# A change to a kernel

A Trainium2 kernel in raw Bass. Each change is traced through the code before it is run; then its result is given, and at the end why.

## The inputs

From the reference program:

~~~python
kernel_name = 'mk_seq_preln_d1_jaxref_r8_2d3d94'
_drawn_inputs = setup_inputs
def setup_inputs(seed: int=0):
    np.random.seed(seed)
    _w = jnp.asarray
    def _L0_attn_setup():
        import jax, jax.numpy as jnp
        import numpy as np
        N_HEADS = 16
        ROPE_BASE = 10000.0
        def _rope_tables(seq_len, d_head, dtype):
            inv_freq = 1.0 / ROPE_BASE ** (jnp.arange(0, d_head, 2, dtype=jnp.float32) / d_head)
            t = jnp.arange(seq_len, dtype=jnp.float32)
            freqs = t[:, None] * inv_freq[None, :]
            return (jnp.cos(freqs).astype(dtype), jnp.sin(freqs).astype(dtype))
        def _apply_rope(x, cos, sin):
            half = x.shape[-1] // 2
            x1, x2 = (x[..., :half], x[..., half:])
            return jnp.concatenate([x1 * cos - x2 * sin, x2 * cos + x1 * sin], axis=-1)
        key = jax.random.key(seed)
        k1, k2, k3 = jax.random.split(key, 3)
        d_model = 128
        x = jax.random.normal(k1, (2, 256, d_model), dtype=jnp.float32)
        w_qkv = jax.random.normal(k2, (d_model, 3 * d_model), dtype=jnp.float32) * d_model ** (-0.5)
        w_out = jax.random.normal(k3, (d_model, d_model), dtype=jnp.float32) * d_model ** (-0.5)
        return {'x': x, 'w_qkv': w_qkv, 'w_out': w_out}
    _L0_attn_in = _L0_attn_setup()
    def _L0_ffn_setup():
        import jax, jax.numpy as jnp
        import numpy as np
        B, S, D = (8, 512, 128)
        E, R, K = (6, 16, 2)
        key = jax.random.key(seed)
        ks = jax.random.split(key, 9)
        sc = 0.02
        return {'x': jax.random.normal(ks[0], (B, S, D), jnp.float32), 'base_W': jax.random.normal(ks[1], (D, D), jnp.float32) * sc, 'base_b': jax.random.normal(ks[2], (D,), jnp.float32) * sc, 'shared_A': jax.random.normal(ks[3], (R, D), jnp.float32) * sc, 'shared_B': jax.random.normal(ks[4], (D, R), jnp.float32) * sc, 'routed_A': jax.random.normal(ks[5], (E, R, D), jnp.float32) * sc, 'routed_B': jax.random.normal(ks[6], (E, D, R), jnp.float32) * sc, 'router_W': jax.random.normal(ks[7], (E, D), jnp.float32) * sc, 'router_b': jax.random.normal(ks[8], (E,), jnp.float32) * sc}
    _L0_ffn_in = _L0_ffn_setup()
    _d = {'L0_attn_x': _L0_attn_in['x'], 'L0_attn_w_qkv': _L0_attn_in['w_qkv'], 'L0_attn_w_out': _L0_attn_in['w_out'], 'L0_ffn_base_W': _L0_ffn_in['base_W'], 'L0_ffn_base_b': _L0_ffn_in['base_b'], 'L0_ffn_shared_A': _L0_ffn_in['shared_A'], 'L0_ffn_shared_B': _L0_ffn_in['shared_B'], 'L0_ffn_routed_A': _L0_ffn_in['routed_A'], 'L0_ffn_routed_B': _L0_ffn_in['routed_B'], 'L0_ffn_router_W': _L0_ffn_in['router_W'], 'L0_ffn_router_b': _L0_ffn_in['router_b']}
    _x0 = _d['L0_attn_x']
    _d['L0_attn_x'] = jax.random.normal(jax.random.fold_in(jax.random.key(seed), 1), (1, 2048, 128), dtype=_x0.dtype)
    del _x0
    return _d
def setup_inputs(seed=0):
    import zlib
    import numpy as np
    out = dict(_drawn_inputs(seed))
    spreads = {}
    factors = {'L0_ffn_base_b': 2.956,
     'L0_ffn_shared_A': 3.329,
     'L0_ffn_shared_B': 3.351,
     'L0_ffn_routed_A': 4.586,
     'L0_ffn_routed_B': 4.614,
     'L0_ffn_router_W': 5.675,
     'L0_ffn_router_b': 8.0}
    for name, (base, spread) in spreads.items():
        noise = np.random.default_rng([zlib.crc32(name.encode()), seed]).standard_normal(out[name].shape)
        drawn = base * np.exp(spread * noise) if base else spread * noise
        out[name] = jnp.asarray(drawn.astype(out[name].dtype))
    for name, factor in factors.items():
        out[name] = (out[name] * factor).astype(out[name].dtype)
    return out
~~~

## The kernel

This version passes the check below.

~~~python
from contextlib import ExitStack
import concourse.bass as bass
import numpy as np
from concourse import mybir
F32 = mybir.dt.float32
BF16 = mybir.dt.bfloat16
I32 = mybir.dt.int32
ALU = mybir.AluOpType
ACT = mybir.ActivationFunctionType
AX = mybir.AxisListType
P = 128
S = 2048
D = 128
H = 16
DH = D // H
NP = H // 2
CH = 512
NC = S // CH
TC = CH // P
NT = S // P
GH = 4
NG = H // GH
E, R = 6, 16
RD = R + E * R
SCALE = DH ** -0.5
EPS = 1e-5
BOUND = 60.0
MASKED = -3.0e38
ONE_ONE = float(np.array([0x3F803F80], np.uint32).view(np.float32)[0])
SLOTS = ((0, 0), (0, 1), (1, 0), (1, 1), (0, 2), (2, 0))
SHIFT = 2 * DH * len(SLOTS)
SHIFT_ROWS = 3
ROWS = SHIFT + 2 * SHIFT_ROWS
K_ORDER = sorted((part, slot) for slot, (part, _) in enumerate(SLOTS))
Q_ORDER = sorted((part, slot) for slot, (_, part) in enumerate(SLOTS))
NS = 3
NPB = 7
LAG = 5
def plan():
    units, blocks = [], []
    for c in range(NC):
        for g in range(NG):
            work = [("full", kt) for kt in range(4 * c + 1)] + [("ends", 4 * c + 1), ("mid", 4 * c + 2)]
            for n, (kind, kt) in enumerate(work):
                diagonal = kt >= 4 * c
                mine = []
                for pair in ((0, 1),) if kind == "mid" else ((0,), (1,)):
                    mine.append(len(units))
                    units.append(dict(c=c, g=g, kind=kind, kt=kt, pairs=pair, diagonal=diagonal, block=len(blocks)))
                blocks.append(dict(c=c, g=g, kind=kind, kt=kt, units=mine, first=n == 0,
                                   last=n == len(work) - 1, diagonal=diagonal))
    return units, blocks
UNITS, BLOCKS = plan()
MASKS_THROUGH = [sum(u["diagonal"] for u in UNITS[:n + 1]) for n in range(len(UNITS))]
FIRST_UNIT = [next(n for n, u in enumerate(UNITS) if u["c"] == c) for c in range(NC)]
SECOND_GROUP = [next(n for n, u in enumerate(UNITS) if u["c"] == c and u["g"] == 1) for c in range(NC)]
def blocks_by_unit():
    due = {}
    for b, block in enumerate(BLOCKS):
        at = block["units"][-1] + LAG
        due.setdefault(min(at, FIRST_UNIT[1] - 1) if block["c"] == 0 else at, []).append(b)
    return due
def pieces(unit_kind):
    return {"full": [(0, 0, CH, 0)],
            "ends": [(0, P, CH - P, 0), (2, CH - P, P, CH - P)],
            "mid": [(0, 2 * P, 2 * P, 0)]}[unit_kind]
PROJECT = ("L", "T", "K", "KS", "Q", "QS", "V", "B", "S0", "S1")
NO_PRODUCT = ("L", "S0", "S1", "W")
FEEDS_EARLY = ("KS", "QS")
FINISH = ("N0", "N1", "A", "O", "X", "R", "W", "U", "F")
ROOM = {"T": 1.3, "K": 1.4, "KS": 1.4, "Q": 1.4, "QS": 1.4, "V": 4.5, "B": 1, "S0": 1, "S1": 2.5, "L": 4,
        "N0": 1.6, "N1": 1.6, "A": 1.4, "O": 6.5, "X": 1.4, "R": 4.0, "W": 5.0, "U": 1.6, "F": 7.0}
WARM = {"N0": 3, "A": 4, "O": 3, "X": 22, "R": 3, "U": 26, "F": 3}
WARM_START = 14
FIRST_AT = 4
def schedule():
    jobs = [(name, 0) for name in PROJECT]
    first, at = len(jobs), {}
    at_unit = FIRST_AT
    for c in range(NC):
        begin = FIRST_UNIT[c]
        end = FIRST_UNIT[c + 1] if c + 1 < NC else len(UNITS)
        at_unit = max(at_unit, begin + (LAG + 2 if c else 0))
        ahead = [(name, c + 1) for name in PROJECT] if c + 1 < NC else []
        behind = [(name, c - 1) for name in FINISH] if c else []
        spare = (end - begin) - 14 - sum(ROOM[name] for name, _ in ahead + behind)
        more = max(0.0, spare) / max(1, len(ahead + behind)) if c else 0.0
        for job in ahead + behind:
            at.setdefault(min(int(at_unit), end - 1), []).append(len(jobs))
            at_unit += ROOM[job[0]] + (more if job in behind else 0.0)
            jobs.append(job)
    tail = list(range(len(jobs), len(jobs) + len(FINISH)))
    jobs += [(name, NC - 1) for name in FINISH]
    return jobs, first, at, tail
JOBS, FIRST_JOBS, JOBS_AT, TAIL_JOBS = schedule()
JOB = {job: n for n, job in enumerate(JOBS)}
PRODUCTS = [sum(name not in NO_PRODUCT for name, _ in JOBS[:n + 1]) for n in range(len(JOBS))]
def build(nc, x, w_qkv, rope_c, rope_s, w_out, w_down, w_up, w_base, router_b, ident, head_sum,
          pick_sums, own_rows, lower, future, out):
    x_t = x.rearrange("(n p) d -> p n d", p=P)
    out_t = out.rearrange("(n p) d -> p n d", p=P)
    with ExitStack() as ctx:
        def sb(name, shape, dt=F32):
            return ctx.enter_context(nc.sbuf_tensor(name, shape, dt))
        def sem(name):
            return ctx.enter_context(nc.semaphore(name))
        wqkv = sb("wqkv", [P, 5, D])
        wout = sb("wout", [P, D])
        wdown = sb("wdown", [P, RD + E])
        wup = sb("wup", [RD + 1, D])
        wbase = sb("wbase", [P, D])
        rbias = sb("rbias", [P, E])
        idf = sb("idf", [P, P])
        idb = sb("idb", [P, P], BF16)
        hsum = sb("hsum", [P, H])
        pick = sb("pick", [P, GH * (DH + 1)])
        own = sb("own", [P, 2])
        low = sb("low", [P, E, E])
        fut = sb("fut", [P, P])
        futb = sb("futb", [P, P], BF16)
        cosT = sb("cosT", [P, 2, CH])
        sinT = sb("sinT", [P, 2, CH])
        xs = sb("xs", [P, NT, D])
        kst = sb("kst", [P, H, S], BF16)
        kpair = sb("kpair", [P, NP, CH], BF16)
        qst = sb("qst", [P, NP, S], BF16)
        va = sb("va", [P, NT, H, DH + 1])
        pbuf = sb("pbuf", [P, NPB, 2 * CH])
        oT = sb("oT", [P, 2, NG, CH])
        xn = sb("xn", [P, TC, D])
        xnT = sb("xnT", [P, CH])
        rot = sb("rot", [P, 2, CH])
        rest = sb("rest", [P, 2, CH])
        parts = sb("parts", [P, 2, 3, CH], BF16)
        stats = sb("stats", [P, TC, 6])
        mv = sb("mv", [P, TC, 2])
        var = sb("var", [P, TC])
        rstd = sb("rstd", [P, TC])
        sq = sb("sq", [P, TC])
        absmax = sb("absmax", [P, 2])
        kmax = sb("kmax", [P, 1])
        bnd = sb("bnd", [P, 1])
        bmax = sb("bmax", [1, 1])
        flag = sb("flag", [1, NC], I32)
        rec = sb("rec", [P, 2, H])
        att = sb("att", [P, TC, D])
        low_rank = sb("low_rank", [P, TC, P])
        lg = sb("lg", [P, TC, E])
        small = sb("small", [P, TC])
        chosen = sb("chosen", [P, TC])
        gate = sb("gate", [P, TC, E])
        above = sb("above", [P, TC, E, E])
        ties = sb("ties", [P, TC, E, E])
        rank = sb("rank", [P, TC, E])
        rmax = sb("rmax", [P, TC, H])
        mparts = sb("mparts", [P, TC, 2, SHIFT_ROWS, NP])
        mrest = sb("mrest", [P, TC, H])
        mbf = sb("mbf", [P, TC, H], BF16)
        mrow = sb("mrow", [2 * SHIFT_ROWS * NP, CH], BF16)
        ps = ctx.enter_context(nc.psum_tensor("ps", [P, NS, 2, CH], F32))
        po = ctx.enter_context(nc.psum_tensor("po", [P, CH], F32))
        pm = ctx.enter_context(nc.psum_tensor("pm", [P, CH], F32))
        def bank(n):
            name, c = JOBS[n]
            if c == 0 and name in ("K", "KS", "Q", "QS", "V"):
                at = ("K", "KS", "Q", "QS", "V").index(name)
                return ps[:, at // 2, at % 2, :]
            if n == TAIL_JOBS[1]:
                return ps[:, 0, 0, :]
            if n == TAIL_JOBS[-1]:
                return ps[:, 1, 0, :]
            return pm[:, :]
        def fed(n):
            if JOBS[n][1] == 0 and JOBS[n][0] in ("K", "KS", "Q", "QS", "V"):
                return 2
            if n == TAIL_JOBS[1]:
                return PRODUCTS[n - 1]
            return PRODUCTS[n]
        x_in = [sem(f"x_in{c}") for c in range(NC)]
        rope_in = [sem(f"rope_in{c}") for c in range(NC)]
        ident_in, qkv_in, const_in, ffn_in = sem("ident_in"), sem("qkv_in"), sem("const_in"), sem("ffn_in")
        zeroed = sem("zeroed")
        ones_set = sem("ones_set")
        warm_ready = sem("warm_ready")
        vec = sem("vec")
        parts_ready = sem("parts_ready")
        keys_in = [sem(f"keys_in{c}") for c in range(NC)]
        queries_in = [sem(f"queries_in{c}") for c in range(NC)]
        keys_ready = sem("keys_ready")
        v_ready = sem("v_ready")
        flag_ready = sem("flag_ready")
        job_fed = sem("job_fed")
        job_full = sem("job_full")
        scores_ready = sem("scores_ready")
        exp_ready = sem("exp_ready")
        masked = sem("masked")
        block_done = sem("block_done")
        o_free = sem("o_free")
        logits_ready = sem("logits_ready")
        logits_exp = sem("logits_exp")
        y_ready = sem("y_ready")
        stored = sem("stored")
        max_scores = [sem(f"max_scores{c}") for c in range(NC)]
        max_taken = [sem(f"max_taken{c}") for c in range(NC)]
        max_vec = [sem(f"max_vec{c}") for c in range(NC)]
        max_rows = [sem(f"max_rows{c}") for c in range(NC)]
        max_stacked = [sem(f"max_stacked{c}") for c in range(NC)]
        block = ctx.enter_context(nc.Block())
        def at_flag(engine, c):
            engine.wait_ge(flag_ready, c + 1)
            return engine.value_load(flag[0:1, c:c + 1], min_val=0, max_val=1)
        @block.sync
        def _(sp):
            def load_chunk(c):
                cols = slice(c * CH, (c + 1) * CH)
                sp.dma_start(xs[:, c * TC:(c + 1) * TC, :], x_t[:, c * TC:(c + 1) * TC, :]).then_inc(x_in[c], 16)
                if c == 0:
                    sp.dma_start(idf[:, :], ident).then_inc(ident_in, 16)
                    sp.dma_start(wqkv[:, :, :], w_qkv).then_inc(qkv_in, 16)
                sp.dma_start(cosT[:, c % 2, :], rope_c[:, cols]).then_inc(rope_in[c], 16)
                sp.dma_start(sinT[:, c % 2, :], rope_s[:, cols]).then_inc(rope_in[c], 16)
            def stack(c):
                if c:
                    sp.wait_ge(keys_ready, 2 * c)
                for part, r in K_ORDER:
                    sp.wait_ge(parts_ready, 6 * c + part + 1)
                    sp.dma_start(kpair[2 * r * DH:2 * (r + 1) * DH, :, :], parts[:, 0, part, :]).then_inc(keys_in[c], 16)
                for part, r in Q_ORDER:
                    sp.wait_ge(parts_ready, 6 * c + 3 + part + 1)
                    sp.dma_start(qst[2 * r * DH:2 * (r + 1) * DH, :, c * CH:(c + 1) * CH],
                                 parts[:, 1, part, :]).then_inc(queries_in[c], 16)
            def stack_maxima(c):
                with sp.If(at_flag(sp, c) > 0):
                    sp.wait_ge(max_rows[c], 1)
                    sp.dma_start(qst[SHIFT:SHIFT + 2 * SHIFT_ROWS, :, c * CH:(c + 1) * CH],
                                 mrow[:, :]).then_inc(max_stacked[c], 16)
                    sp.wait_ge(max_stacked[c], 16)
            def store(c):
                sp.wait_ge(y_ready, c + 1)
                sp.dma_start(out_t[:, c * TC:(c + 1) * TC, :], xs[:, c * TC:(c + 1) * TC, :]).then_inc(stored, 16)
            load_chunk(0)
            load_chunk(1)
            for dst, src in ((own, own_rows), (pick, pick_sums), (hsum, head_sum), (fut, future)):
                sp.dma_start(dst[:, :], src).then_inc(const_in, 16)
            sp.dma_start(low[:, :, :], lower).then_inc(const_in, 16)
            stack(0)
            for dst, src in ((wout, w_out), (wdown, w_down), (wup, w_up), (wbase, w_base), (rbias, router_b)):
                sp.dma_start(dst[:, :], src).then_inc(ffn_in, 16)
            stack_maxima(0)
            for c in range(1, NC):
                stack(c)
                if 2 <= c + 1 < NC:
                    load_chunk(c + 1)
                if c >= 2:
                    store(c - 2)
                stack_maxima(c)
            store(NC - 2)
            store(NC - 1)
            sp.wait_ge(stored, 16 * NC)
        @block.gpsimd
        def _(pool):
            nc.gpsimd.memset(qst[SHIFT:ROWS, :, :].bitcast(F32), 0.0).then_inc(zeroed, 1)
            for u, unit in enumerate(UNITS):
                if not unit["diagonal"]:
                    continue
                pool.wait_ge(exp_ready, u + 1)
                buf = pbuf[:, u % NPB, :]
                if unit["kind"] == "mid":
                    edges = [buf.rearrange("p (h q) -> p h q", h=4)[:, :, 0:P]]
                else:
                    heads = buf.rearrange("p (h q) -> p h q", h=2)
                    edges = [heads[:, :, place:place + P] for _, _, _, place in pieces(unit["kind"])]
                for edge in edges:
                    ins = nc.gpsimd.affine_select(out=edge, in_=edge, compare_op=ALU.is_ge, fill=0.0, base=0,
                                                  pattern=[[0, edge.shape[1]], [1, P]], channel_multiplier=-1)
                ins.then_inc(masked, 1)
        @block.scalar
        def _(act):
            for u, unit in enumerate(UNITS):
                act.wait_ge(scores_ready, u + 1)
                if u >= NPB:
                    act.wait_ge(block_done, UNITS[u - NPB]["block"] + 1)
                nc.scalar.activation(pbuf[:, u % NPB, :], ps[:, u % NS, :, :].rearrange("p b q -> p (b q)"),
                                     ACT.Exp, scale=SCALE).then_inc(exp_ready, 1)
                for n in JOBS_AT.get(u, ()):
                    if JOBS[n][0] == "R":
                        act.wait_ge(logits_ready, JOBS[n][1] + 1)
                        nc.scalar.activation(gate[:, :, :], lg[:, :, :], ACT.Exp).then_inc(logits_exp, 1)
            act.wait_ge(logits_ready, NC)
            nc.scalar.activation(gate[:, :, :], lg[:, :, :], ACT.Exp).then_inc(logits_exp, 1)
        @block.vector
        def _(dve):
            steps = [0]
            def then(ins):
                steps[0] += 1
                ins.then_inc(vec, 1)
                dve.wait_ge(vec, steps[0])
            def inverse_sqrt():
                then(nc.vector.tensor_scalar(var[:, :], mv[:, :, 1], EPS, None, ALU.add))
                then(nc.vector.tensor_scalar(rstd[:, :].bitcast(I32), var[:, :].bitcast(I32), -0.5, float(0x5F3759DF),
                                             ALU.mult, ALU.add))
                for _ in range(3):
                    then(nc.vector.tensor_tensor(sq[:, :], rstd[:, :], rstd[:, :], ALU.mult))
                    then(nc.vector.scalar_tensor_tensor(sq[:, :], sq[:, :], -0.5, var[:, :], ALU.mult, ALU.mult))
                    then(nc.vector.scalar_tensor_tensor(rstd[:, :], sq[:, :], 1.5, rstd[:, :], ALU.add, ALU.mult))
            def moments(c):
                for t in range(TC):
                    ins = nc.vector.bn_stats(stats[:, t, :], xs[:, c * TC + t, :])
                then(ins)
                for t in range(TC):
                    ins = nc.vector.bn_aggr(mv[:, t, :], stats[:, t, :])
                then(ins)
            def layernorm(c):
                inverse_sqrt()
                for t in range(TC):
                    ins = nc.vector.tensor_scalar(xn[:, t, :], xs[:, c * TC + t, :], mv[:, t, 0:1], rstd[:, t:t + 1],
                                                  ALU.subtract, ALU.mult)
                then(ins)
            def evacuate(block_index):
                b = BLOCKS[block_index]
                dve.wait_ge(block_done, block_index + 1)
                nc.vector.tensor_copy(oT[:, b["c"] % 2, b["g"], :], po[:, :]).then_inc(o_free, 1)
            def rotate(which, c, product, swapped):
                if not swapped:
                    dve.wait_ge(rope_in[c], 32)
                    then(nc.vector.tensor_tensor(rot[:, which, :], product, cosT[:, c % 2, :], ALU.mult))
                else:
                    then(nc.vector.tensor_tensor(rest[:, which, :], product, sinT[:, c % 2, :], ALU.mult))
                    nc.vector.engine_nop().then_inc(job_fed, 1)
                    then(nc.vector.tensor_tensor(rot[:, which, :], rot[:, which, :], rest[:, which, :], ALU.add))
            def split(which, c):
                if c:
                    dve.wait_ge(keys_in[c - 1], 16 * len(SLOTS))
                    dve.wait_ge(queries_in[c - 1], 16 * len(SLOTS))
                whole, left, part = rot[:, which, :], rest[:, which, :], parts[:, which, :, :]
                done = 6 * c + 3 * which
                nc.vector.tensor_copy(part[:, 0, :], whole).then_inc(parts_ready, 1)
                dve.wait_ge(parts_ready, done + 1)
                then(nc.vector.tensor_tensor(left, whole, part[:, 0, :], ALU.subtract))
                nc.vector.tensor_copy(part[:, 1, :], left).then_inc(parts_ready, 1)
                dve.wait_ge(parts_ready, done + 2)
                nc.vector.tensor_tensor(part[:, 2, :], left, part[:, 1, :], ALU.subtract).then_inc(parts_ready, 1)
            def bound(c):
                then(nc.vector.tensor_reduce(absmax[:, :], rot[:, :, :], AX.X, ALU.max, apply_absolute_value=True))
                if c:
                    then(nc.vector.tensor_tensor(kmax[:, :], kmax[:, :], absmax[:, 0:1], ALU.max))
                else:
                    then(nc.vector.tensor_copy(kmax[:, :], absmax[:, 0:1]))
                then(nc.vector.tensor_tensor(bnd[:, :], absmax[:, 1:2], kmax[:, :], ALU.mult))
            def choose():
                shape = [P, TC, E, E]
                this, other = (gate[:, :, :].unsqueeze(3).broadcast_to(shape), gate[:, :, :].unsqueeze(2).broadcast_to(shape))
                per_token = small[:, :].unsqueeze(2).broadcast_to([P, TC, E])
                then(nc.vector.tensor_tensor(ties[:, :, :, :], other, this, ALU.is_equal))
                nc.vector.tensor_reduce(small[:, :], gate[:, :, :], AX.X, ALU.add)
                then(nc.vector.tensor_tensor(ties[:, :, :, :], ties[:, :, :, :],
                                             low[:, :, :].unsqueeze(1).broadcast_to(shape), ALU.mult))
                then(nc.vector.tensor_tensor(above[:, :, :, :], other, this, ALU.is_gt))
                then(nc.vector.tensor_tensor(above[:, :, :, :], above[:, :, :, :], ties[:, :, :, :], ALU.add))
                then(nc.vector.tensor_reduce(rank[:, :, :], above[:, :, :, :], AX.X, ALU.add))
                then(nc.vector.scalar_tensor_tensor(gate[:, :, :], rank[:, :, :], 1.5, gate[:, :, :], ALU.is_lt, ALU.mult))
                then(nc.vector.tensor_reduce(chosen[:, :], gate[:, :, :], AX.X, ALU.add))
                then(nc.vector.scalar_tensor_tensor(small[:, :], small[:, :], 1e-6, chosen[:, :], ALU.mult, ALU.add))
                then(nc.vector.reciprocal(small[:, :], small[:, :]))
                then(nc.vector.tensor_tensor(gate[:, :, :], gate[:, :, :], per_token, ALU.mult))
            def take(n):
                name, c = JOBS[n]
                if name not in NO_PRODUCT:
                    dve.wait_ge(job_full, PRODUCTS[n])
                tiles = slice(c * TC, (c + 1) * TC)
                product = bank(n)
                by_tile = product.rearrange("p (t d) -> p t d", t=TC)
                if name == "L":
                    if c != 1:
                        dve.wait_ge(x_in[c], 16)
                        moments(c)
                    layernorm(c)
                elif name in ("T", "A", "X"):
                    then(nc.vector.tensor_copy(xnT[:, :], product))
                elif name in ("K", "KS", "Q", "QS"):
                    which = 0 if name[0] == "K" else 1
                    rotate(which, c, product, len(name) == 2)
                    if len(name) == 2:
                        split(which, c)
                    if name == "QS":
                        bound(c)
                elif name == "V":
                    nc.vector.tensor_copy(va[:, tiles, :, 0:DH],
                                          product.rearrange("p (t h d) -> p t h d", t=TC, h=H)).then_inc(v_ready, 1)
                    dve.wait_ge(v_ready, c + 1)
                elif name[0] == "S":
                    if name == "S0":
                        dve.wait_ge(keys_in[c], 16 * len(SLOTS))
                    pairs = slice(0, GH // 2) if name == "S0" else slice(GH // 2, NP)
                    for e in range(2):
                        ins = nc.vector.tensor_scalar(kst[0:ROWS, 2 * pairs.start + e:2 * pairs.stop:2, c * CH:(c + 1) * CH],
                                                      kpair[0:ROWS, pairs, :], own[0:ROWS, e:e + 1], None, ALU.mult)
                    ins.then_inc(keys_ready, 1)
                elif name == "B":
                    then(nc.vector.tensor_reduce(bmax[:, :], product[0:1, 0:H], AX.X, ALU.max))
                    nc.vector.tensor_scalar(flag[0:1, c:c + 1], bmax[:, :], BOUND / SCALE, None,
                                            ALU.is_gt).then_inc(flag_ready, 1)
                elif name[0] == "N":
                    two = slice(2 * int(name[1]), 2 * int(name[1]) + 2)
                    heads = product[:, 0:2 * H * (DH + 1)].rearrange("p (t h d) -> p t h d", t=2, h=H)
                    then(nc.vector.reciprocal(rec[:, :, :], heads[:, :, :, DH]))
                    then(nc.vector.tensor_tensor(att[:, two, :].rearrange("p t (h d) -> p t h d", h=H),
                                                 heads[:, :, :, 0:DH],
                                                 rec[:, :, :].unsqueeze(3).broadcast_to([P, 2, H, DH]), ALU.mult))
                elif name == "O":
                    then(nc.vector.tensor_tensor(xs[:, tiles, :], by_tile, xs[:, tiles, :], ALU.add))
                    moments(c)
                    layernorm(c)
                elif name == "R":
                    dve.wait_ge(ffn_in, 16 * 5)
                    nc.vector.tensor_copy(low_rank[:, :, 0:RD], by_tile[:, :, 0:RD])
                    then(nc.vector.tensor_tensor(lg[:, :, :], by_tile[:, :, RD:RD + E],
                                                 rbias[:, :].unsqueeze(1).broadcast_to([P, TC, E]), ALU.add))
                    then(nc.vector.tensor_reduce(small[:, :], lg[:, :, :], AX.X, ALU.max))
                    nc.vector.tensor_tensor(lg[:, :, :], lg[:, :, :], small[:, :].unsqueeze(2).broadcast_to([P, TC, E]),
                                            ALU.subtract).then_inc(logits_ready, 1)
                elif name == "W":
                    dve.wait_ge(logits_exp, c + 1)
                    choose()
                    routed = low_rank[:, :, R:RD].rearrange("p t (e r) -> p t e r", e=E)
                    then(nc.vector.tensor_tensor(routed, routed,
                                                 gate[:, :, :].unsqueeze(3).broadcast_to([P, TC, E, R]), ALU.mult))
                elif name == "U":
                    then(nc.vector.tensor_copy(att[0:RD + 1, :, :].rearrange("p t d -> p (t d)"), product[0:RD + 1, :]))
                elif name == "F":
                    nc.vector.tensor_tensor(xs[:, tiles, :], by_tile, xs[:, tiles, :], ALU.add).then_inc(y_ready, 1)
                    dve.wait_ge(y_ready, c + 1)
                if name not in FEEDS_EARLY and n + 1 < len(JOBS) and JOBS[n + 1][0] not in NO_PRODUCT:
                    nc.vector.engine_nop().then_inc(job_fed, 1)
            def row_maxima(c):
                with dve.If(at_flag(dve, c) > 0):
                    for t in range(TC):
                        width = (c * TC + t + 1) * P
                        with dve.Fori(0, NP) as pair:
                            for e in range(2):
                                dve.wait_ge(max_scores[c], t * H + pair * 2 + (e + 1))
                                nc.vector.tensor_reduce(
                                    rmax[:, t, bass.ds(pair * 2 + e, 1)],
                                    ps[:, :, :, :].rearrange("p a b q -> p (a b q)")[:, 0:width],
                                    AX.X, ALU.max).then_inc(max_taken[c], 1)
                    dve.wait_ge(max_taken[c], TC * H)
                    n = [0]
                    def after(ins):
                        n[0] += 1
                        ins.then_inc(max_vec[c], 1)
                        dve.wait_ge(max_vec[c], n[0])
                    after(nc.vector.tensor_scalar(mrest[:, :, :], rmax[:, :, :], -1.0, None, ALU.mult))
                    by_half = mbf[:, :, :].rearrange("p t (n e) -> p t e n", e=2)
                    for part in range(SHIFT_ROWS):
                        after(nc.vector.tensor_copy(mbf[:, :, :], mrest[:, :, :]))
                        for t in range(TC):
                            after(nc.vector.tensor_copy(mparts[:, t, :, part, :], by_half[:, t, :, :]))
                        if part + 1 < SHIFT_ROWS:
                            after(nc.vector.tensor_tensor(mrest[:, :, :], mrest[:, :, :], mbf[:, :, :], ALU.subtract))
                    dve.wait_ge(max_scores[c], TC * H + 1)
                    nc.vector.tensor_copy(mrow[:, :], ps[0:2 * SHIFT_ROWS * NP, 0, 0, :]).then_inc(max_rows[c], 1)
                    dve.wait_ge(max_rows[c], 1)
                nc.vector.engine_nop()
            nc.vector.memset(po[:, :], 0.0).then_inc(ones_set, 1)
            nc.vector.memset(va[:, :, :, DH:DH + 1], 1.0).then_inc(ones_set, 1)
            nc.vector.memset(kpair[SHIFT:ROWS, :, :].bitcast(F32), ONE_ONE).then_inc(ones_set, 1)
            nc.vector.memset(low_rank[:, :, RD:P], 1.0).then_inc(ones_set, 1)
            nc.vector.memset(xnT[:, :], 0.0).then_inc(warm_ready, 1)
            for n in range(FIRST_JOBS):
                take(n)
                if JOBS[n][0] == "L":
                    dve.wait_ge(x_in[1], 16)
                    moments(1)
                if JOBS[n][0] == "T":
                    dve.wait_ge(ident_in, 16)
                    dve.wait_ge(const_in, 16 * 5)
                    nc.vector.tensor_copy(idb[:, :], idf[:, :]).then_inc(ones_set, 1)
                    nc.vector.tensor_copy(futb[:, :], fut[:, :]).then_inc(ones_set, 1)
            row_maxima(0)
            due = blocks_by_unit()
            for u in range(len(UNITS)):
                if u in FIRST_UNIT[1:]:
                    row_maxima(FIRST_UNIT.index(u))
                for b in due.get(u, ()):
                    if BLOCKS[b]["last"]:
                        evacuate(b)
                for n in JOBS_AT.get(u, ()):
                    take(n)
            evacuate(len(BLOCKS) - 1)
            for n in TAIL_JOBS:
                take(n)
        @block.tensor
        def _(pe):
            def scores(u):
                unit = UNITS[u]
                c, g, kt = unit["c"], unit["g"], unit["kt"]
                if u >= NS:
                    pe.wait_ge(exp_ready, u - NS + 1)
                elif u == NS - 1:
                    pe.wait_ge(v_ready, 1)
                per_pair = len(unit["pairs"])
                for at, pair in enumerate(unit["pairs"]):
                    for e in range(2):
                        head = g * GH + pair * 2 + e
                        for dk, q0, n, place in pieces(unit["kind"]):
                            bank = e if per_pair == 1 else at
                            place += 0 if per_pair == 1 else e * 2 * P
                            key = (kt + dk) * P
                            q = c * CH + q0
                            ins = nc.tensor.matmul(ps[:, u % NS, bank, place:place + n], kst[0:ROWS, head, key:key + P],
                                                   qst[0:ROWS, g * 2 + pair, q:q + n], start=True, stop=True)
                ins.then_inc(scores_ready, 1)
            def values(b):
                blk = BLOCKS[b]
                last_unit = blk["units"][-1]
                if blk["diagonal"]:
                    pe.wait_ge(masked, MASKS_THROUGH[last_unit])
                else:
                    pe.wait_ge(exp_ready, last_unit + 1)
                if blk["first"]:
                    pe.wait_ge(v_ready, blk["c"] + 1)
                    group = blk["c"] * NG + blk["g"]
                    if group:
                        pe.wait_ge(o_free, group)
                what = pieces(blk["kind"])
                for i, (dk, q0, n, place) in enumerate(what):
                    for j in range(GH):
                        head = blk["g"] * GH + j
                        if blk["kind"] == "mid":
                            buf, at = last_unit, j * 2 * P
                        else:
                            buf, at = blk["units"][j // 2], (j % 2) * CH + place
                        ins = nc.tensor.matmul(po[32 * j:32 * j + DH + 1, q0:q0 + n], va[:, blk["kt"] + dk, head, :],
                                               pbuf[:, buf % NPB, at:at + n], start=blk["first"],
                                               stop=blk["last"] and i + 1 == len(what), skip_group_check=True)
                ins.then_inc(block_done, 1)
            def base(product):
                for t in range(TC):
                    nc.tensor.matmul(product[:, t * P:(t + 1) * P], xnT[:, t * P:(t + 1) * P], wbase[:, :],
                                     start=t == 0, stop=False, skip_group_check=True)
            def job(n):
                name, c = JOBS[n]
                if name in NO_PRODUCT:
                    return
                pe.wait_ge(job_fed, fed(n))
                product = bank(n)
                tile = lambda t: slice(t * P, (t + 1) * P)
                if name in ("T", "A", "X"):
                    src = {"T": xn, "A": att, "X": xn}[name]
                    for t in range(TC):
                        ins = nc.tensor.transpose(product[:, tile(t)], src[:, t, :], idf[:, :])
                elif name in ("K", "KS", "Q", "QS"):
                    which = ("K", "KS", "Q", "QS").index(name)
                    ins = nc.tensor.matmul(product, wqkv[:, which, :], xnT[:, :], start=True, stop=True)
                elif name == "V":
                    for t in range(TC):
                        ins = nc.tensor.matmul(product[:, tile(t)], xnT[:, tile(t)], wqkv[:, 4, :], start=True, stop=True)
                elif name == "B":
                    pe.wait_ge(const_in, 16 * 5)
                    ins = nc.tensor.matmul(product[0:1, 0:H], bnd[:, :], hsum[:, :], start=True, stop=True)
                elif name[0] == "N":
                    pe.wait_ge(o_free, (c + 1) * NG)
                    width = GH * (DH + 1)
                    for i in range(2):
                        for g in range(NG):
                            at = (i * NG + g) * width
                            ins = nc.tensor.matmul(product[:, at:at + width], oT[:, c % 2, g, tile(2 * int(name[1]) + i)],
                                                   pick[:, :], start=True, stop=True)
                elif name == "O":
                    pe.wait_ge(ffn_in, 16 * 5)
                    for t in range(TC):
                        ins = nc.tensor.matmul(product[:, tile(t)], xnT[:, tile(t)], wout[:, :], start=True, stop=True)
                elif name == "R":
                    for t in range(TC):
                        ins = nc.tensor.matmul(product[:, t * P:t * P + RD + E], xnT[:, tile(t)], wdown[:, :],
                                               start=True, stop=True)
                    if n in TAIL_JOBS:
                        ins.then_inc(job_full, 1)
                        base(bank(TAIL_JOBS[-1]))
                        return
                elif name == "U":
                    for t in range(TC):
                        ins = nc.tensor.transpose(product[0:RD + 1, tile(t)], low_rank[:, t, 0:RD + 1], idf[:, :])
                elif name == "F":
                    if n not in TAIL_JOBS:
                        base(product)
                    for t in range(TC):
                        ins = nc.tensor.matmul(product[:, tile(t)], att[0:RD + 1, t, :], wup[:, :], start=False, stop=True,
                                               skip_group_check=True)
                ins.then_inc(job_full, 1)
            def row_maxima(c):
                with pe.If(at_flag(pe, c) > 0):
                    pe.wait_ge(keys_ready, 2 * c + 2)
                    pe.wait_ge(queries_in[c], 16 * len(SLOTS))
                    if c:
                        pe.wait_ge(exp_ready, FIRST_UNIT[c])
                    for t in range(TC):
                        tile = c * TC + t
                        keys = (tile + 1) * P
                        with pe.Fori(0, NP) as pair:
                            for e in range(2):
                                if t == 0 and e == 0:
                                    with pe.If(pair > 0):
                                        pe.wait_ge(max_taken[c], pair * 2)
                                    pe.nop()
                                else:
                                    pe.wait_ge(max_taken[c], t * H + pair * 2 + e)
                                for k0 in range(0, keys, CH):
                                    n = min(CH, keys - k0)
                                    bank = k0 // CH
                                    edge = k0 + n == keys
                                    ins = nc.tensor.matmul(ps[:, bank // 2, bank % 2, 0:n],
                                                           qst[0:ROWS, bass.ds(pair, 1), tile * P:(tile + 1) * P],
                                                           kst[0:ROWS, bass.ds(pair * 2 + e, 1), k0:k0 + n],
                                                           start=True, stop=not edge, skip_group_check=True)
                                ins = nc.tensor.matmul(ps[:, bank // 2, bank % 2, n - P:n], idb[:, :], futb[:, :],
                                                       start=False, stop=True, skip_group_check=True)
                                ins.then_inc(max_scores[c], 1)
                    pe.wait_ge(max_taken[c], TC * H)
                    pe.wait_ge(max_vec[c], 1 + SHIFT_ROWS * (1 + TC) + SHIFT_ROWS - 1)
                    rows = 2 * SHIFT_ROWS * NP
                    for t in range(TC):
                        ins = nc.tensor.transpose(ps[0:rows, 0, 0, t * P:(t + 1) * P],
                                                  mparts[:, t, :, :, :].rearrange("p a b n -> p (a b n)"), idf[:, :])
                    ins.then_inc(max_scores[c], 1)
                    pe.wait_ge(max_stacked[c], 16)
                pe.nop()
            def keep_warm(times, zeros):
                for _ in range(times):
                    nc.tensor.matmul(ps[:, NS - 1, 1, :], zeros[0:ROWS, 0:P], zeros[0:ROWS, 0:CH], start=True, stop=True)
            pe.wait_ge(warm_ready, 1)
            keep_warm(WARM_START, xnT[:, :].bitcast(BF16))
            pe.wait_ge(ident_in, 16)
            pe.wait_ge(qkv_in, 16)
            for n in range(FIRST_JOBS):
                job(n)
            pe.wait_ge(ones_set, 6)
            pe.wait_ge(zeroed, 1)
            due = blocks_by_unit()
            for u in range(len(UNITS)):
                if u in FIRST_UNIT:
                    c = FIRST_UNIT.index(u)
                    row_maxima(c)
                    pe.wait_ge(keys_ready, 2 * c + 1)
                    pe.wait_ge(queries_in[c], 16 * len(SLOTS))
                if u in SECOND_GROUP:
                    pe.wait_ge(keys_ready, 2 * SECOND_GROUP.index(u) + 2)
                scores(u)
                for b in due.get(u, ()):
                    values(b)
                for n in JOBS_AT.get(u, ()):
                    job(n)
            for u in range(len(UNITS), len(UNITS) + LAG):
                for b in due.get(u, ()):
                    values(b)
            for n in TAIL_JOBS:
                keep_warm(WARM.get(JOBS[n][0], 0), kst[:, 0, :])
                job(n)
def rope_tables(order):
    inv = (np.float32(1.0) / np.float32(10000.0) ** (np.arange(0, DH, 2, dtype=np.float32) / np.float32(DH))).astype(np.float32)
    angle = (np.arange(S, dtype=np.float32)[:, None] * inv[None, :]).astype(np.float32)
    half = DH // 2
    d = order % DH
    cos, sin = np.cos(angle), np.sin(angle)
    sign = np.where(d < half, -1.0, 1.0).astype(np.float32)
    return np.ascontiguousarray(cos[:, d % half].T), np.ascontiguousarray((sin[:, d % half] * sign).T)
def kernel(L0_attn_x, L0_attn_w_qkv, L0_attn_w_out, L0_ffn_base_W, L0_ffn_base_b, L0_ffn_shared_A,
           L0_ffn_shared_B, L0_ffn_routed_A, L0_ffn_routed_B, L0_ffn_router_W, L0_ffn_router_b):
    from concourse import bacc
    from concourse.bass_utils import run_bass_kernel_spmd
    e, d, n = np.meshgrid(np.arange(2), np.arange(DH), np.arange(NP), indexing="ij")
    order = ((2 * n + e) * DH + d).reshape(-1)
    swapped = ((2 * n + e) * DH + (d + DH // 2) % DH).reshape(-1)
    w = np.asarray(L0_attn_w_qkv)
    w_q, w_k, w_v = w[:, :D], w[:, D:2 * D], w[:, 2 * D:]
    cos, sin = rope_tables(order)
    arrays = {
        "x": np.asarray(L0_attn_x).reshape(S, D),
        "w_qkv": np.stack([w_k[:, order], w_k[:, swapped], w_q[:, order], w_q[:, swapped], w_v], axis=1),
        "rope_c": cos,
        "rope_s": sin,
        "w_out": np.asarray(L0_attn_w_out),
        "w_down": np.concatenate([np.asarray(L0_ffn_shared_A), np.asarray(L0_ffn_routed_A).reshape(E * R, D),
                                  np.asarray(L0_ffn_router_W)]).T,
        "w_up": np.concatenate([np.asarray(L0_ffn_shared_B).T,
                                np.asarray(L0_ffn_routed_B).transpose(0, 2, 1).reshape(E * R, D),
                                np.asarray(L0_ffn_base_b)[None, :]]),
        "w_base": np.asarray(L0_ffn_base_W).T,
        "router_b": np.broadcast_to(np.asarray(L0_ffn_router_b)[None, :], (P, E)),
        "ident": np.eye(P, dtype=np.float32),
        "head_sum": (order[:, None] // DH == np.arange(H)[None, :]).astype(np.float32),
        "pick_sums": np.eye(P, dtype=np.float32).reshape(P, GH, P // GH)[:, :, :DH + 1].reshape(P, -1),
        "own_rows": (np.concatenate([np.arange(SHIFT) // DH % 2, np.arange(P - SHIFT) // SHIFT_ROWS])[:, None]
                     == np.arange(2)[None, :]).astype(np.float32),
        "lower": np.broadcast_to(np.tril(np.ones((E, E), np.float32), -1)[None], (P, E, E)),
        "future": np.triu(np.full((P, P), MASKED, np.float32), 1),
    }
    arrays = {name: np.ascontiguousarray(a) for name, a in arrays.items()}
    nc = bacc.Bacc("TRN2", target_bir_lowering=False, num_devices=1)
    args = {name: nc.dram_tensor(f"{name}_dram", a.shape, F32, kind="ExternalInput").ap() for name, a in arrays.items()}
    out = nc.dram_tensor("out_dram", (S, D), F32, kind="ExternalOutput").ap()
    build(nc, **args, out=out)
    result = run_bass_kernel_spmd(nc, [{f"{name}_dram": a for name, a in arrays.items()}], core_ids=[0])
    return result.results[0]["out_dram"].reshape(1, S, D)
~~~

## The check

Each version is built for the chip and then run in the instruction-level simulator with its race detector on. The run must end, and the outputs must be finite and agree with the reference within bounds. A version can fail by a data race, a semaphore race, a deadlock, NaN or inf, wrong values, a read of memory that it has not written, or a refusal by the build. The simulator fills memory that was never written with NaN and refuses most reads of bytes that still belong to an earlier tile. The race detector takes semaphore waits and drains, with what follows from them, as order. Queue order serves between TensorE's matmuls and transposes, except in the row-tile case below; on another engine it does not order a compute instruction's write after an earlier compute instruction's read, whatever the distance. It also counts as data races, when nothing orders them, two engines on one PSUM bank and 32-partition quadrant, reads included; two matmuls from different row tiles of one tiling mode into one bank and quadrant; and two Pool instructions in which different Q7 cores both read or both write the same 16 partitions, the cores being counted from each operand's start partition. A wait on an engine's compute instruction covers its earlier compute instructions. Most reads of SBUF or PSUM bytes last written under another tensor's name are refused, padding included.

## Change 1, to the kernel above

~~~diff
--- before.py
+++ after.py
@@ -70,7 +70,7 @@
 FINISH = ("N0", "N1", "A", "O", "X", "R", "W", "U", "F")
 ROOM = {"T": 1.3, "K": 1.4, "KS": 1.4, "Q": 1.4, "QS": 1.4, "V": 4.5, "B": 1, "S0": 1, "S1": 2.5, "L": 4,
         "N0": 1.6, "N1": 1.6, "A": 1.4, "O": 6.5, "X": 1.4, "R": 4.0, "W": 5.0, "U": 1.6, "F": 7.0}
-WARM = {"N0": 3, "A": 4, "O": 3, "X": 22, "R": 3, "U": 26, "F": 3}
+WARM = {"N0": 3, "A": 4, "O": 3, "X": 22, "R": 3, "U": 19, "F": 3}
 WARM_START = 14
 FIRST_AT = 4
 def schedule():
@@ -260,6 +260,8 @@
         @block.gpsimd
         def _(pool):
             nc.gpsimd.memset(qst[SHIFT:ROWS, :, :].bitcast(F32), 0.0).then_inc(zeroed, 1)
+            pool.wait_ge(zeroed, 1)
+            nc.gpsimd.memset(va[:, :, :, DH:DH + 1], 1.0).then_inc(zeroed, 1)
             for u, unit in enumerate(UNITS):
                 if not unit["diagonal"]:
                     continue
@@ -461,11 +463,10 @@
                     nc.vector.tensor_copy(mrow[:, :], ps[0:2 * SHIFT_ROWS * NP, 0, 0, :]).then_inc(max_rows[c], 1)
                     dve.wait_ge(max_rows[c], 1)
                 nc.vector.engine_nop()
+            nc.vector.memset(xnT[:, :], 0.0).then_inc(warm_ready, 1)
             nc.vector.memset(po[:, :], 0.0).then_inc(ones_set, 1)
-            nc.vector.memset(va[:, :, :, DH:DH + 1], 1.0).then_inc(ones_set, 1)
             nc.vector.memset(kpair[SHIFT:ROWS, :, :].bitcast(F32), ONE_ONE).then_inc(ones_set, 1)
             nc.vector.memset(low_rank[:, :, RD:P], 1.0).then_inc(ones_set, 1)
-            nc.vector.memset(xnT[:, :], 0.0).then_inc(warm_ready, 1)
             for n in range(FIRST_JOBS):
                 take(n)
                 if JOBS[n][0] == "L":
@@ -634,8 +635,8 @@
             pe.wait_ge(qkv_in, 16)
             for n in range(FIRST_JOBS):
                 job(n)
-            pe.wait_ge(ones_set, 6)
-            pe.wait_ge(zeroed, 1)
+            pe.wait_ge(ones_set, 5)
+            pe.wait_ge(zeroed, 2)
             due = blocks_by_unit()
             for u in range(len(UNITS)):
                 if u in FIRST_UNIT:
~~~

### Trace

1. Hunks in order.
 - `WARM["U"]` goes from 26 to 19: fewer warm-up matmuls before tail job U, into `ps[:, 2, 1, :]`.
 - Pool gains `pool.wait_ge(zeroed, 1)` and a memset of `va[:, :, :, 8:9]` to 1.0, incrementing `zeroed`.
 - Vector's `xnT` memset, with `warm_ready`, moves to the front, and its `va` memset and one `ones_set` increment go.
 - PE waits for `ones_set` 5 and `zeroed` 2.

2. WARM count. `keep_warm(WARM.get(JOBS[n][0], 0), kst[:, 0, :])` reads rows 0:102 of `kst` and writes ps slot 2 bank 1. Could 19 in place of 26 lose an order? Job U still waits `pe.wait_ge(job_fed, fed(n))` after the loop. The last exponentials of slot 2 are covered by `values`, which waits on `exp_ready` or on `masked` (Pool itself waits on `exp_ready`) for every unit before the tail. Tail products use pm, ps(0,0) and ps(1,0), never ps(2,1). The number carries no synchronisation.

3. `ones_set` count. Increments left are po, kpair, low_rank, then idb and futb in the first jobs after T: 3 + 2 = 5. All come from Vector. No other engine increments this semaphore, so 5 can only mean all five. The threshold is reachable: Vector's T step needs only DMAs and the PE transposes, which precede PE's wait.

4. `zeroed` values. Pool: memset qst to 1, wait 1, memset va to 2. PE waits only for 2. The second increment is issued after the wait on 1 has passed, so the wait for 1 can only be met by the first. No cycle: Pool needs nothing from another engine before reaching 2.

5. Neighbours on Pool. The first memset covers partitions 96:102 starting at 96, so its core counted from the start is 0. The second starts at 0 and covers all 128, so partitions 96..111 belong to core 6. Do two different cores write one 16-partition group unordered? The Trainium skill's GPSIMD reference says consecutive Pool instructions are no barrier between cores and calls for a wait on the producer's semaphore. `pool.wait_ge(zeroed, 1)` is that wait. The later `affine_select` operands start at partition 0 like the va memset, and their `exp_ready` waits follow PE scores issued after `zeroed` 2.

6. The operand of the new memset: va is F32 in SBUF, 16 × 16 elements per partition at a 36-byte step from byte 32, aligned to 4. It is no PSUM operand. Legal for Pool.

7. Pool against Vector on va. For c=0 Vector writes `va[:, 0:4, :, 0:DH]`, bytes 0..31 of each 36-byte group, possibly while Pool writes bytes 32..35. For c=3 tiles 12:16 have the same split. No byte is shared. The shared port may delay one of them, which affects time only.

8. Readers of the ones column. `values` uses `va[:, kt + dk, head, :]` with 9 columns, into po. The first such matmul follows PE's `zeroed` 2 wait and `v_ready`. The first-job V products on PE do not read va. Every read of the column therefore follows its write.

9. The moved xnT memset. PE's `wait_ge(warm_ready, 1)` used to cover the po, va, kpair and low_rank memsets too; now it covers xnT only. Which PE work before `ones_set` 5 touches those? Warm-up reads xnT and writes ps bank 5. First jobs use pm (bank 7) and ps banks 0 to 4, reading xn, idf, xnT, wqkv, bnd and hsum. The po memset is in bank 6, so it cannot collide with them. po, low_rank and va are reached only after the later waits.

10. xnT rewrite. Vector's T copy into xnT comes after `dve.wait_ge(job_full, 1)`, the transposes behind the 14 warm matmuls on PE, so those reads are finished. The earlier memset precedes Vector's own `vec` waits in moments(0), so it is finished as well.

11. kpair rows 96:102 on Vector. S0 reads `kpair[0:ROWS, ...]`; dozens of `then` waits on later Vector instructions lie between and cover the memset. The stacking DMAs fill rows 0:96, disjoint partitions. low_rank column 112 is written by memset and read by PE in job U, after `ones_set` 5; job R's copy touches only 0:112.

12. Weighing: no fault stands. The riskiest new access is Pool's full-partition va memset beside the qst memset and before PE's value products; `pool.wait_ge(zeroed, 1)` and `pe.wait_ge(zeroed, 2)` close it. What remains is a detector that would treat interleaved byte ranges in va as one span, which nothing printed suggests. The forecast is a pass.

Verdict before the run: it passes the check (chance of passing: 94 in 100).

### Result

The version passed the check.

## Why change 1 passed

A near version failed with a data race:

~~~text
RaceCondition: Serialization hazard (Pool instruction with Q7 core 0 writing SBUF partitions 96-111 then Pool instruction with Q7 core 6 writing SBUF partitions 96-111): the earlier instruction is Pool instruction #5 and engine Pool is only synchronized with Pool instructions through #4 when the current instruction issues; two Q7 cores both reading, or both writing, the same 16 SBUF partitions at the same time can corrupt data and hang the Pool engine (seen on trn2 hardware). Make the Pool engine wait for the earlier instruction's completion before it issues the current one.
Earlier instruction:
[cut]
~~~

From that version to this one:

~~~diff
--- before.py
+++ after.py
@@ -261,4 +261,5 @@
         def _(pool):
             nc.gpsimd.memset(qst[SHIFT:ROWS, :, :].bitcast(F32), 0.0).then_inc(zeroed, 1)
+            pool.wait_ge(zeroed, 1)
             nc.gpsimd.memset(va[:, :, :, DH:DH + 1], 1.0).then_inc(zeroed, 1)
             for u, unit in enumerate(UNITS):
~~~

The weakest place is Pool's new pair of memsets. The first writes `qst[SHIFT:ROWS, :, :]`, with `SHIFT` 96 and `ROWS` 102, so its operand starts at partition 96 and Q7 core 0 writes there. The second writes `va[:, :, :, DH:DH + 1]` from partition 0, so core 6 writes partitions 96-111. The tensors differ, but the partition group is shared, and nothing in Pool's instruction order holds one core for another.

The near version differs only by lacking `pool.wait_ge(zeroed, 1)`. Its message names exactly core 0, then core 6, both writing SBUF partitions 96-111, with Pool synchronised only through the instruction before the earlier one. With the wait, the second memset issues after the first has completed.

The deciding rule, two cores writing the same 16 partitions, is stated in the message and in the check's text. The Trainium skill's GPSIMD reference adds that consecutive Pool instructions are no barrier between cores.

The rest holds by counts: five `ones_set` increments remain for PE's wait of 5, and PE's `zeroed` wait of 2 needs both memsets before any `values` matmul reads the ones column. A chip run of either version is not run.

The trace in hindsight. The forecast was right. Step 5 decided it: it counted core 0 for the memset starting at 96 and core 6 for the one starting at 0, and closed the clash with `pool.wait_ge(zeroed, 1)`. The near version's message confirms both cores and the partition group.

No step on which the verdict rests is false. Recounted: 3 + 2 = 5 for `ones_set`, 2 for `zeroed`, a 36-byte step from byte 32, and column 112 of `low_rank`.

The doubt in step 12, a detector treating interleaved byte ranges in `va` as one span, rested on a guess about the checker; the pass shows no such report on this kernel. Step 7's side remark that the shared port may delay one of the two is false: Vector's copy into `va` reads PSUM, so it cannot run in a 2-port mode, and by the Trainium skill's SBUF page such an instruction does not contend with Pool. The remark concerned time only and leaves the verdict as it is.

To carry over. When a change adds a Pool instruction beside another whose operand starts at a different partition, count the Q7 cores from each start, even for different tensors, and look for a completion wait between them wherever different cores write the same 16 partitions.
